# A change to a kernel

A Trainium2 kernel in Tile. Each change is traced through the code before it is run; then its result is given, and at the end why.

## The inputs

The reference program's inputs, by name, type and shape:

~~~text
x: float32 [64, 32, 256]
ctx_512: float32 [64, 257, 64]
L0_xattn_Wq: float32 [256, 256]
L0_xattn_Wkv_expand: float32 [512, 64]
L0_xattn_Wout: float32 [256, 256]
L0_attn_g_norm: float32 [256]
L0_attn_Wq: float32 [256, 2048]
L0_attn_Wkv: float32 [256, 256]
L0_attn_Wout: float32 [2048, 256]
L0_attn_g_out: float32 [256]
L0_ffn_Wr: float32 [16, 256]
L0_ffn_br: float32 [16]
L0_ffn_W1: float32 [1024, 256]
L0_ffn_W2: float32 [256, 1024]
L1_xattn_Wq: float32 [2048, 256]
L1_xattn_w_kc_q: float32 [16, 128, 192]
L1_xattn_w_kc_kv: float32 [16, 128, 64]
L1_xattn_W_qr: float32 [16, 192, 64]
L1_xattn_W_kr: float32 [16, 64, 64]
L1_xattn_Wo: float32 [256, 2048]
L1_attn_Wq: float32 [16, 256, 16]
L1_attn_bq: float32 [16, 16]
L1_attn_Wk: float32 [4, 256, 16]
L1_attn_bk: float32 [4, 16]
L1_attn_Wv: float32 [4, 256, 16]
L1_attn_bv: float32 [4, 16]
L1_ffn_router_w: float32 [256, 8]
L1_ffn_gate_w: float32 [8, 256, 512]
L1_ffn_up_w: float32 [8, 256, 512]
L1_ffn_down_w: float32 [8, 512, 256]
~~~

## The kernel

This version passes the check below. Parts that the changes do not touch are left out, as marked.

~~~python
from contextlib import ExitStack
import concourse.bass as bass
import concourse.tile as tile
from concourse import mybir
from concourse._compat import with_exitstack
F32 = mybir.dt.float32
AF = mybir.ActivationFunctionType
ALU = mybir.AluOpType
AX = mybir.AxisListType
PSUM = bass.MemoryType.PSUM
P = 128
B, S, D = 64, 32, 256
NT = B * S // P
NG = NT // 4
KC = D // P
NKV, DC = 257, 64
NH = 16
NE = 8
HR = 64
MIX = NE // 2
NS = NT + MIX
# ... lines 22 to 36 left out
def perceiver_kernel(ctx: ExitStack, tc: tile.TileContext, a: dict, out: bass.AP):
# ... lines 38 to 188 left out
    def transposed(xn, ps, g, name, gain=None):
        xT = xtp.tile([P, KC, 512], F32, tag="xT", name=f"xT_{name}{g}")
        for k in range(KC):
            tp = ps.tile([P, 512], F32, tag="mm", name=f"tp_{name}{g}_{k}")
# ... lines 193 to 201 left out
    def transposed_part(xn, xT, ps, k, name, tag="mm"):
# ... lines 203 to 220 left out
    def heads_on_partitions(s, ps, t, work, name):
        pt = ps.tile([P, 512], F32, tag="PT", name=f"ptp_{name}{t}")
# ... lines 223 to 283 left out
    def keys_of(g, ps, part):
# ... lines 285 to 288 left out
        for i in range(2 * part, 2 * part + 2):
            kv_ps = ps.tile([P, D], F32, tag="mm", name=f"kvp{g}_{i}")
# ... lines 291 to 309 left out
    def turn_keys(g, ps):
        kv = keys[g]
        kT_ps = ps.tile([P, 512], F32, tag="mm", name=f"kTp{g}")
# ... lines 313 to 317 left out
    with tc.tile_pool(name="wA", bufs=2) as work, tc.tile_pool(
        name="psA", bufs=1, space=PSUM
    ) as ps1, tc.tile_pool(
        name="psA2", bufs=2, space=PSUM
    ) as ps2, tc.manual_schedule(engines={mybir.EngineType.PE}):
# ... lines 323 to 331 left out
        def group(g, part):
# ... lines 333 to 338 left out
            if part == 0:
                feats[g][2] = transposed(lat.pop(g), ps2, g, "a")
            qT, kd, xT = feats[g]
            for o in range(KC):
                osl = slice(o * P, (o + 1) * P)
                if part == 1:
                    q_ps = ps2.tile([P, 512], F32, tag="mm", name=f"qa{g}_{o}")
# ... lines 346 to 350 left out
                if part == 2:
                    k_ps = ps2.tile([P, 512], F32, tag="mm", name=f"ka{g}_{o}")
# ... lines 353 to 366 left out
        def score(t):
            g, i = divmod(t, 4)
            qT, kd, _ = feats[g]
            s_ps = ps1.tile([P, 4, 512], F32, tag="S", name=f"S_a{t}")
# ... lines 371 to 383 left out
        def values(t):
            vd = vals[t] = work.tile([P, 4, 4, 4, NH], F32, tag="vd", name=f"vda{t}", bufs=3)
            v_ps = [ps2.tile([P, 512], F32, tag="mm", name=f"va{t}_{z}") for z in range(2)]
            for jj in range(2):
                for z in range(2):
                    zs = slice(64 * z, 64 * z + 64)
                    for r in range(4):
                        nc.tensor.matmul(
                            v_ps[z][32 * r : 32 * r + 32, jj * D : (jj + 1) * D],
# ... lines 393 to 398 left out
            for z in range(2):
                for jj in range(2):
                    nc.vector.tensor_tensor(
                        vd[:, 2 * z + jj],
                        v_ps[z][:, jj * D : (jj + 1) * D].rearrange(
# ... lines 404 to 408 left out
        def gather(t):
            pT, vd = turned.pop(t), vals.pop(t)
            o_ps = ps1.tile([P, KC, P], F32, tag="o", name=f"oa{t}")
            for j in range(4):
                for c in range(4):
                    p0 = 64 * (c % 2)
                    nc.tensor.matmul(
                        o_ps[p0 : p0 + 64, c // 2, j * S : (j + 1) * S],
                        vd[:, j, c].rearrange("p h d -> p (h d)"),
                        pT[:, c, j * S : (j + 1) * S],
                        start=True,
                        stop=True,
                    )
            oT = ctxo[t] = work.tile([P, KC, P], F32, tag="oT", name=f"oTa{t}")
            nc.scalar.copy(oT, o_ps)
            if 2 <= t < 10:
                z, h4 = divmod(t - 2, 4)
                if z == 0:
                    dst = b_q[:, h4 // 2, (h4 % 2) * 1024 : (h4 % 2) * 1024 + 1024]
                    src = a["b_wq"].rearrange("(k p) o -> p k o", p=P)[
                        :, h4 // 2, (h4 % 2) * 1024 : (h4 % 2) * 1024 + 1024
                    ]
                    nc.gpsimd.tensor_copy(dst[:, 0:1], oT[:, 0, 0:1])
                else:
                    dst = b_o[:, 4 * h4 : 4 * h4 + 4, :]
                    src = a["b_wo"].rearrange("(h p) o -> p h o", p=P)[:, 4 * h4 : 4 * h4 + 4, :]
                    nc.gpsimd.tensor_copy(dst[:, 0, 0:1], oT[:, 0, 0:1])
                nc.sync.dma_start(dst, src)
        def project(t):
            oT = ctxo.pop(t)
            y_ps = ps1.tile([P, D], F32, tag="o", name=f"ya{t}")
# ... lines 440 to 444 left out
        warm = ps2.tile([P, 256], F32, tag="mm", name="warm")
# ... lines 446 to 464 left out
        for t in range(NT + 2):
# ... lines 466 to 471 left out
            if t < NT:
                turned[t] = heads_on_partitions(sc.pop(t), ps1, t, work, "a")
            if t + 1 < NT:
                power(t + 1)
            if 1 <= t <= NT:
                gather(t - 1)
# ... lines 478 to 490 left out
    def choose_turn(g, ps, work):
        xn = choice[g]
        xT = choice[g] = work.tile([P, KC, 512], F32, tag="xTr", name=f"xTr{g}", bufs=1)
        for k in range(KC):
            tp = ps.tile([P, 512], F32, tag="mm", name=f"tpr{g}_{k}")
# ... lines 496 to 501 left out
    def choose_blocks(g, ps, work):
        xT = choice[g]
        lg = work.tile([P, 4, 16], F32, tag="lg", name=f"lgc{g}", bufs=1)
        l_ps = ps.tile([P, 4, 16], F32, tag="mm", name=f"lpc{g}")
# ... lines 506 to 543 left out
    def choose_store(g, ps, work):
        mask = choice.pop(g)[2]
        mT_ps = ps.tile([16, 512], F32, tag="mm", name=f"mTp{g}")
# ... lines 547 to 583 left out
    COUNTS = {
        "tri": ([[1, P]], -1, P),
        "n128": ([[P, NT]], 0, NT),
        "ntile": ([[1, NS]], 0, NS),
        "half": ([[1, NE]], 0, NE),
        "part": ([[0, MIX], [HR, 2]], 0, NE),
# ... lines 590 to 648 left out
    def rotate(t, work):
        ct, rt, na, lb = fetched.pop(t)
# ... lines 651 to 665 left out
    with tc.tile_pool(name="wB", bufs=2) as work, tc.tile_pool(
        name="psB", bufs=1, space=PSUM
    ) as ps1, tc.tile_pool(name="psB2", bufs=2, space=PSUM) as ps2, tc.manual_schedule(
# ... lines 669 to 674 left out
    ):
# ... lines 676 to 680 left out
        def query_part(n_):
# ... lines 682 to 689 left out
            q_ps = ps2.tile([P, 2, 256], F32, tag="mm", name=f"qb{pair}_{h2}")
# ... lines 691 to 711 left out
        def similar(t):
            g, i = divmod(t, 4)
            kT = keys[g][0]
            qT, q2 = queries[t // 2], squares.pop(t)
            s_ps = ps1.tile([P, 512], F32, tag="S", name=f"Sb{t}")
            ss_ps = ps1.tile([P, 512], F32, tag="W", name=f"ssb{t}", bufs=4)
# ... lines 718 to 744 left out
        def share(t):
            pT = sims[t]
            den = ps1.tile([P, 512], F32, tag="W", name=f"denb{t}", bufs=4)
# ... lines 748 to 751 left out
        def gather(t):
            g, i = divmod(t, 4)
            kv, pT = keys[g][1], sims.pop(t)
            oT = ctxo[t] = work.tile([P, NH, P], F32, tag="oT", name=f"oTb{t}", bufs=1)
            av = [ps1.tile([P, 512], F32, tag="W", name=f"avb{t}_{j}", bufs=4) for j in range(4)]
            for j in range(4):
                jsl = slice(j * S, (j + 1) * S)
                nc.tensor.matmul(av[j], kv[jsl, i, P:], pT[jsl, :], start=True, stop=True)
            for j in range(4):
                jsl = slice(j * S, (j + 1) * S)
                avr = av[j].rearrange("p (h q) -> p h q", h=NH)
                if j % 2 == 0:
                    nc.vector.tensor_copy(oT[:, :, jsl], avr)
                else:
                    nc.scalar.copy(oT[:, :, jsl], avr)
        def project(t):
            oT = ctxo.pop(t)
            y_ps = outs[t] = ps1.tile([P, D], F32, tag="y", name=f"yb{t}")
# ... lines 770 to 783 left out
        def norm_out(t):
            y_ps, mv, sd = outs.pop(t)
# ... lines 786 to 804 left out
        for n_ in range(AHEAD):
# ... lines 806 to 827 left out
        ff, late = {}, []
        def ff_late():
            for fn in late:
                fn()
            late.clear()
        def ff_begin():
            ff["xT"] = transposed(ff["xn"], ps2, 0, "c")
        def ff_hidden(f):
            if f == 0:
                ff["h"] = work.tile([P, 8, 512], F32, tag="qT", name="hc0")
            late.append(hidden(0, f, ff["xT"], ff["mb"][f], ff["h"][:, f, :], ps2, "mm"))
        def ff_output(i):
            output(0, [ff["h"][:, f, :] for f in range(8)], i, ps2, "mm")
# ... lines 841 to 850 left out
        for f, (slot, place) in enumerate(
            ((13, 2), (13, 3), (14, 0), (14, 1), (14, 2), (14, 3), (15, 0), (15, 1))
        ):
            at(slot, place, lambda f=f: ff_hidden(f))
        for i, (slot, place) in enumerate(((15, 3), (15, 3), (16, 0), (16, 1))):
# ... lines 856 to 858 left out
        for t in range(NT + 1):
# ... lines 860 to 868 left out
            if t > 0:
                gather(t - 1)
# ... lines 871 to 898 left out
            if t > 2:
                for t_ in {3: (0, 1), NT: (NT - 2, NT - 1)}.get(t, (t - 2,)):
                    nc.gpsimd.tensor_copy(xf[t_][:, D : D + 1], token[:, t_ : t_ + 1])
# ... lines 902 to 910 left out
    with tc.tile_pool(name="wC", bufs=2) as work, tc.tile_pool(
        name="psCh", bufs=2, space=PSUM
    ) as ps_h, tc.tile_pool(name="psC", bufs=2, space=PSUM) as ps2, tc.manual_schedule(
# ... lines 914 to 1067 left out
    with mbw, wd1:
# ... lines 1069 to 1071 left out
        with tc.tile_pool(name="wD", bufs=2) as work, tc.tile_pool(
            name="psD", bufs=1, space=PSUM
        ) as ps1, tc.tile_pool(
            name="psD2", bufs=2, space=PSUM
        ) as ps2, tc.manual_schedule(engines={mybir.EngineType.PE}):
# ... lines 1077 to 1099 left out
            def e_features(g, part, o, ps, tag="mm"):
# ... lines 1101 to 1137 left out
            def query_part(gh, r2):
                if r2 == 0:
                    queries[gh] = work.tile([P, 8, 8, S], F32, tag="qT", name=f"qTd{gh}")
                d_queries(gh, r2, ps1, "mm")
# ... lines 1142 to 1172 left out
            def turn(b):
                pT = work.tile([P, 2, 512], F32, tag="pT", name=f"pTd{b}")
                for c in range(2):
                    pt = ps2.tile([P, 512], F32, tag="PT", name=f"pt{b}_{c}")
# ... lines 1177 to 1187 left out
                o_ps = ps1.tile([P, 256], F32, tag="o", name=f"od{b}")
                del probs[b]
                probsT[b] = pT, o_ps
            def gather(b):
                t, j = divmod(b, 4)
                if j == 0:
                    ctxo[t] = work.tile([P, 8, P], F32, tag="co", name=f"co{t}")
                (ct, na), (pT, o_ps) = rot[t], probsT.pop(b)
                for c in range(2):
                    for hh in range(2):
                        nc.tensor.matmul(
                            o_ps[64 * hh : 64 * hh + 64, :],
                            na[:, j, c, :],
                            pT[:, c, hh * 256 : (hh + 1) * 256],
                            start=(c == 0),
                            stop=(c == 1),
                        )
                nc.vector.tensor_scalar(
                    ctxo[t][:, :, j * S : (j + 1) * S],
                    o_ps.rearrange("p (r q) -> p r q", r=8),
                    ct[:, j, NKV - 1 : NKV],
                    None,
                    ALU.add,
                )
            def project(t):
                co = ctxo.pop(t)
                y_ps = ps1.tile([P, D], F32, tag="mm", name=f"yd{t}")
# ... lines 1215 to 1222 left out
            for g in range(1, NG):
# ... lines 1224 to 1227 left out
                def half(k, g=g):
                    if k == 0:
                        latT[g] = xtp.tile([P, KC, 512], F32, tag="xT", name=f"xT_d{g}")
                    transposed_part(lat[g], latT[g], ps1, k, f"d{g}")
# ... lines 1232 to 1239 left out
            for z, b_ in enumerate((51, 55, 56, 58, 59)):
                steps[b_] = lambda z=z: (
                    transposed_part(lat["e"], feats[0][2], ps1, z, "e0")
                    if z < KC
                    else e_features(0, z // KC, z % KC, ps1)
                )
            for b in range(NB + 2):
# ... lines 1247 to 1250 left out
                if 1 <= b <= NB:
                    gather(b - 1)
# ... lines 1253 to 1293 left out
    pieces = iter([(e, n_, h) for e in range(NE) for n_ in range(3) for h in range(2)])
    def load_piece():
        e, n_, h = next(pieces, (None,) * 3)
# ... lines 1297 to 1312 left out
    slots = w1.tile([P, NT], mybir.dt.uint32, name="slots")
    ROUTED = ((0, 1, 2, 3),) + tuple((t, t + 1) for t in range(4, NT, 2))
# ... lines 1315 to 1318 left out
    def route_stats(t):
        ts = next(ts for ts in ROUTED if t in ts)
        if t == ts[0]:
            rows[ts] = sm(f"lnf_{t}", [P, 4, 2])
        stats(rows[ts][:, t - ts[0], :], xs[t], f"f{t}")
        if t == ts[-1]:
            route_scale(ts)
    def route_scale(ts):
        n_ = len(ts)
# ... lines 1328 to 1335 left out
    def route_norm(ts):
        sc2, rows[ts] = rows[ts], []
        for i, t in enumerate(ts):
            y = xnp.tile([P, D], F32, tag="xn", name=f"xn_f{t}")
            nc.scalar.activation(
                y, xs[t], AF.Identity, scale=sc2[:, i, 0:1], bias=sc2[:, i, 1:2]
            )
            rows[ts].append(y)
    def route_turn(ts, work, ps, tags):
        n_ = len(ts)
# ... lines 1346 to 1359 left out
    def route(ts, ps, tag):
        n_, t0 = len(ts), ts[0]
        xT = rows.pop(ts)[1]
        l_ps = ps.tile([P, n_, NE], F32, tag=tag, name=f"lpf{t0}")
        for i in range(n_):
            for k in range(KC):
                nc.tensor.matmul(
                    l_ps[:, i, :],
                    xT[:, k, i * P : (i + 1) * P],
                    f_r[:, k, :],
                    start=(k == 0),
                    stop=(k == KC - 1),
                )
        rt = sm(f"rtf_{t0}", [P, n_, NE])
        nc.scalar.activation(rt, l_ps, AF.Exp, scale=-1.0)
        nc.vector.tensor_scalar_add(rt, rt, 1.0)
        nc.vector.reciprocal(rt, rt)
        mx = sm(f"mxf_{t0}", [P, n_])
        nc.vector.tensor_reduce(mx, rt, AX.X, ALU.max)
        nc.vector.tensor_tensor(rt, rt, bc(mx, 2, NE), ALU.is_equal)
        nc.vector.tensor_tensor(rt, rt, bc(desc[:, 0:NE], 1, n_), ALU.mult)
        m2 = sm(f"m2f_{t0}", [P, n_])
        nc.vector.tensor_reduce(m2, rt, AX.X, ALU.max)
        nc.vector.tensor_tensor(oh[:, t0 : t0 + n_, :], rt, bc(m2, 2, NE), ALU.is_equal)
        for i, t in enumerate(ts):
            nc.vector.tensor_add(cum[:, t + 1, :], cum[:, t, :], oh[:, t, :])
            nc.gpsimd.tensor_scalar(xf[t][:, D + 1 : D + 2], mx[:, i : i + 1], 0.5, None, ALU.mult)
    def heat(bank, n_):
        for _ in range(n_):
            nc.tensor.matmul(bank, ident, cst[:, 0:512], start=True, stop=True)
    def places(ts, ps, tag, idle=0):
        n_ = len(ts)
        gs = slice(ts[0], ts[0] + n_)
        bank = ps.tile([P, 512], F32, tag=tag, name=f"rank{ts[0]}")
        heat(bank, idle)
        rank = bank[:, 0 : n_ * NE]
        nc.tensor.matmul(
            rank, tri, oh[:, gs, :].rearrange("p t e -> p (t e)"), start=True, stop=False
        )
        nc.tensor.matmul(
            rank, one, cum[:, gs, :].rearrange("p t e -> p (t e)"), start=False, stop=True
        )
        sl = sm(f"slr_{ts[0]}", [P, n_, NE])
        nc.vector.tensor_tensor(
            sl, rank.rearrange("p (t e) -> p t e", e=NE), bc(base, 1, n_), ALU.add
        )
        nc.vector.tensor_tensor(sl, sl, oh[:, gs, :], ALU.mult)
        slf = sm(f"slf_{ts[0]}", [P, n_])
        nc.vector.tensor_reduce(slf, sl, AX.X, ALU.add)
        for i, t in enumerate(ts):
            place[t] = slf[:, i : i + 1]
    def send(t):
        nc.vector.tensor_copy(slots[:, t : t + 1], place.pop(t))
        d = nc.gpsimd.indirect_dma_start(
            out=srt,
            out_offset=bass.IndirectOffsetOnAxis(ap=slots[:, t : t + 1], axis=0),
            in_=xf[t],
            in_offset=None,
        ).ins
# ... lines 1419 to 1427 stand in the diff
        n = FIRST[z + 1] - FIRST[z]
        cnt = ps.tile([P, NE], F32, tag=tag, name=f"cnt{n_tok}")
        nc.tensor.matmul(cnt, one, cum[:, n_tok, :], start=True, stop=True)
        n_t = w1.tile([P, NE, NT], F32, tag="n_t", name=f"n_t{n_tok}")
        nc.vector.tensor_tensor(
            n_t, bc(cnt, 2, NT), bc(n128h if last else n128e, 1, NE), ALU.is_gt
        )
        if last:
            rows_n = w1.tile([P, NE], F32, name="rows_n")
            nc.vector.tensor_copy(rows_n, cnt)
            kept.update(cnt=rows_n)
        left = w1.tile([P, NE], F32, tag="left", name=f"left{n_tok}")
        nc.vector.tensor_reduce(left, n_t, AX.X, ALU.add)
        if z:
            nc.vector.tensor_sub(left, left, done)
        upto = w1.tile([P, NE], F32, tag="upto", name=f"upto{n_tok}")
        nc.vector.tensor_tensor_scan(upto, one[:, 0:NE], left, 0.0, ALU.mult, ALU.add)
        te = w1.tile([P, n, L], F32, tag="te", name=f"te{n_tok}")
        nc.vector.tensor_tensor(
            te, bc(ntile[:, 0:n], 2, L), bc(upto[:, 0:L], 1, n), ALU.is_ge
        )
        kept.update(z=z, n=n, left=left, upto=upto, te=te)
    def give_rows():
        z, n, left, te = (kept[k] for k in ("z", "n", "left", "te"))
        L = NE - 1
        tef = w1.tile([P, n], F32, tag="tef", name=f"tef{z}")
        nc.vector.tensor_reduce(tef, te, AX.X, ALU.add)
        tei = w1.tile([P, n], I32, name=f"tei{z}")
        nc.vector.tensor_scalar_mul(tef, tef, float(FE))
        nc.vector.tensor_copy(tei, tef)
        step = w1.tile([P, L], F32, tag="step", name=f"step{z}")
        if z:
            nc.vector.tensor_sub(step, jumps, left[:, 0:L])
        else:
            nc.vector.tensor_scalar(step, left[:, 0:L], -1.0, float(NT), ALU.mult, ALU.add)
        nc.vector.tensor_tensor(te, te, bc(step, 1, n), ALU.mult)
        row = w1.tile([P, n], F32, tag="row", name=f"row{z}")
        nc.vector.tensor_reduce(row, te, AX.X, ALU.add)
        nc.vector.tensor_add(row, row, ntile[:, 0:n])
        if z:
            nc.vector.tensor_scalar(row, row, done[:, 0:1], float(P), ALU.add, ALU.mult)
        else:
            nc.vector.tensor_scalar_mul(row, row, float(P))
        rowi = w1.tile([P, n], I32, name=f"rowi{z}")
        nc.vector.tensor_copy(rowi, row)
        kept.update(row=row, tef=tef)
        return rowi, tei
    def give_done():
        L = NE - 1
        n, left, upto = (kept[k] for k in ("n", "left", "upto"))
        nc.vector.tensor_scalar(upto, upto, float(n), 0.0, ALU.subtract, ALU.max)
        nc.vector.tensor_sub(left, left, upto)
        nc.vector.tensor_scalar_max(left, left, 0.0)
        nc.vector.tensor_add(done, done, left)
        nc.vector.tensor_sub(jumps, done[:, 1:NE], done[:, 0:L])
        nc.vector.tensor_scalar_add(jumps, jumps, float(NT))
    kept = {}
    def give_halves():
        L = NE - 1
        cnt, left, upto, row, tef = (kept.pop(z) for z in ("cnt", "left", "upto", "row", "tef"))
# ... lines 1488 to 1499 left out
        vec_.tensor_scalar(over, upto[:, L:NE], float(FULL), 0.0, ALU.subtract, ALU.max)
# ... lines 1501 to 1510 left out
        e_f, r_f = tab("h_ef", [P, MIX, 2]), tab("h_rf", [P, MIX, 2])
        vec_.tensor_scalar_mul(e_f, bc(tef[:, FULL:], 2, 2), 1.0 / FE)
        vec_.tensor_tensor(
            r_f,
            bc(row[:, FULL:], 2, 2),
# ... lines 1516 to 1530 left out
    with tc.tile_pool(name="wE", bufs=2) as work, tc.tile_pool(
        name="psE", bufs=1, space=PSUM
    ) as ps1, tc.manual_schedule(
# ... lines 1534 to 1538 left out
    ):
        ps2 = ps1
# ... lines 1541 to 1566 left out
        def values(t):
            g, i = divmod(t, 4)
            v_ps = ps1.tile([P, 4, DC], F32, tag="v", name=f"ve{t}")
            for j in range(4):
                for k in range(KC):
                    for r in range(4):
                        nc.tensor.matmul(
                            v_ps[32 * r : 32 * r + 32, j, :],
                            feats[g][2][:, k, i * P + j * S : i * P + (j + 1) * S],
                            e_v[:, k, :],
                            start=(k == 0),
                            stop=(k == KC - 1),
                        )
            return v_ps
        def place_values(t, v_ps):
            for r in range(4):
                rs = slice(32 * r, 32 * r + 32)
                dst = vd[t % 3][rs].rearrange("p j c h d -> p (j c) h d")[:, :, r, :NH]
                src = v_ps[rs].rearrange("p j (c d) -> p (j c) d", c=4)
                if r == 0:
                    nc.vector.tensor_copy(dst, src)
                else:
                    nc.scalar.copy(dst, src)
        def gather(t):
            pT = turned.pop(t)
            o_ps = ps1.tile([P, NH, NH + 1], F32, tag="o", name=f"oe{t}")
            for c in range(4):
                for j in range(4):
                    nc.tensor.matmul(
                        o_ps[j * S : (j + 1) * S, 4 * c : 4 * c + 4, :],
                        pT[:, c, j * S : (j + 1) * S],
                        vd[t % 3][:, j, c].rearrange("p h d -> p (h d)"),
                        start=True,
                        stop=True,
                    )
            ri = sm(f"ri_e{t}", [P, NH])
            nc.vector.reciprocal(ri, o_ps[:, :, NH])
            on = work.tile([P, D], F32, tag="on", name=f"one{t}", bufs=1)
            nc.vector.tensor_tensor(
                on.rearrange("p (h d) -> p h d", h=NH), o_ps[:, :, :NH], bc(ri, 2, 16), ALU.mult
            )
            nc.gpsimd.tensor_tensor(xs[t], xs[t], on, ALU.add)
        R = ROUTED
        steps_n = {6: R[0], 8: R[1], 10: R[2], 11: R[3]}
        steps_r = {7: R[0], 9: R[1], 11: R[2], 12: R[3]}
        steps_p = {8: R[0], 10: R[1], 11: R[2], 12: R[3]}
        sends = {9: (0, 1), 10: (2, 3), 11: (4, 5), 12: (6, 7)}
        def router_parts(t):
            fns = []
            if t in steps_r:
                fns.append(lambda: route(steps_r[t], ps2, "mm"))
            if t in (11, 12):
                fns += 2 * [lambda: None]
            if t in steps_p:
                fns.append(lambda: places(steps_p[t], ps2, "mm", idle=int(t > 10)))
            return fns
        landed = mybir.DependencyInfo(mybir.DependencyClass.Sync, mybir.DependencyReason.DATA)
        rows_of, made = {}, {}
        table = {}
# ... lines 1626 to 1632 stand in the diff
            loads.append(ld)
        def load_rows(j):
            z = level(j)
            r = work.tile([P, DP], F32, tag="r", name=f"r{j}", bufs=7)
            if j < NS - MIX:
                row = nc.sync.value_load(
                    table[z][0][0:1, j - FIRST[z] : j - FIRST[z] + 1], min_val=0, max_val=NR - P
                )
                after_sends(nc.sync.dma_start(r, srt[bass.ds(row, P), :]).ins)
            else:
                for h in range(2):
                    m_ = 2 * (j - NS + MIX) + h
                    row = nc.sync.value_load(
                        table["h"][0][0:1, m_ : m_ + 1], min_val=0, max_val=NR - HR
                    )
                    after_sends(
                        nc.sync.dma_start(
                            r[HR * h : HR * h + HR, :], srt[bass.ds(row, HR), :]
                        ).ins
                    )
            rows_of[j] = [r]
        def load_other(j, kinds):
            m_ = 2 * (j - NS + MIX) + 1
            e = nc.sync.value_load(table["h"][1][0:1, m_ : m_ + 1], min_val=0, max_val=NE - 1)
            for n_ in kinds:
                key, k_ = (("f_wg", 2), ("f_wu", 2), ("f_wd", 4))[n_]
                wb = wfp.tile([P, 1024], F32, tag=f"w{n_}", name=f"w{n_}_{j}")
                other[j, n_] = wb
                nc.sync.dma_start(
                    wb.rearrange("p (k i) -> p k i", k=k_),
                    a[key][bass.ds(e, 1)].rearrange("e (k p) i -> p (e k) i", p=P),
                )
        def rows_norm(j):
            r = rows_of[j][0]
            xn = work.tile([P, D], F32, tag="xn", name=f"xns{j}")
# ... lines 1668 to 1674 stand in the diff
            for j_ in range(len(rowsT), min(j, NS)):
                rows_turn(j_, tag)
        def rows_turn(j, tag=None):
            rowsT.append(j)
            xn = rows_of[j].pop()
            tp = ps1.tile([P, KC, P], F32, tag=tag or next(banks), name=f"tps{j}")
            for k in range(KC):
                nc.tensor.transpose(tp[:, k, :], xn[:, k * P : (k + 1) * P], ident)
            xT = work.tile([P, KC, P], F32, tag="xTs", name=f"xTs{j}")
            nc.scalar.copy(xT, tp)
            rows_of[j].append(xT)
        SHARED = 6
        ff_ps, ff_h, other = {}, {}, {}
        gone, normed, rowsT = [], [], []
        def loads_to(j):
            for j_ in range(len(rows_of) + len(gone), min(j, NS)):
                load_rows(j_)
        def norms_to(j):
            for j_ in range(len(normed), min(j, NS)):
                normed.append(j_)
                rows_norm(j_)
        def gate_up_banks(j):
            s_ps = ps_s.tile([P, 4, 512], F32, tag="S", name=f"gus{j}")
            return s_ps[:, 0, :], s_ps[:, 1, :]
        ff_banks = [gate_up_banks]
        def gu_banks():
            s_banks.close()
            ps_gu = s_banks.enter_context(tc.tile_pool(name="psF", bufs=2, space=PSUM))
            ff_banks.append(
                lambda j: [ps_gu.tile([P, 512], F32, tag=z, name=f"{z}s{j}") for z in "gu"]
            )
        def products(j, out_, xT, parts_):
            n_ = out_.shape[-1]
            for k, (c, col) in enumerate(parts_):
                dyn = fw[:, bass.ds(made[j] + col, n_)]
                if j < NS - MIX:
                    runs = [(slice(0, P), dyn)]
                else:
                    runs = [
                        (slice(0, HR), dyn),
                        (slice(HR, P), other[j, col // 1024][:, col % 1024 : col % 1024 + n_]),
                    ]
                for rs, w_ in runs:
                    nc.tensor.matmul(
                        out_[rs, :],
                        xT[:, c, rs],
                        w_,
                        start=(k == 0),
                        stop=(k == len(parts_) - 1),
                    )
        def gate(j):
            z = level(j)
            if j < NS - MIX:
                at_ = table[z][1][0:1, j - FIRST[z] : j - FIRST[z] + 1]
            else:
                m_ = 2 * (j - NS + MIX)
                at_ = table["h"][2][0:1, m_ : m_ + 1]
            made[j] = nc.tensor.value_load(at_, min_val=0, max_val=(NE - 1) * FE)
            ff_ps[j] = ff_banks[-1](j)
            products(j, ff_ps[j][0], rows_of[j][2], [(k, k * 512) for k in range(KC)])
        def up(j):
            products(j, ff_ps[j][1], rows_of[j][2], [(k, 1024 + k * 512) for k in range(KC)])
        def hidden_of(j):
            g_ps, u_ps = ff_ps.pop(j)
            if j < SHARED:
                ff_h[j] = e_w.tile([P, KC, 512], F32, tag="qT", name=f"hs{j}")
                h = ff_h[j][:, 0, :]
            else:
                h = ff_h[j] = work.tile([P, 512], F32, tag="s", name=f"hs{j}")
            nc.scalar.activation(h, g_ps, AF.Tanh, scale=0.5)
            nc.vector.scalar_tensor_tensor(h, h, 1.0, g_ps, ALU.add, ALU.mult)
            nc.vector.tensor_tensor(h, h, u_ps, ALU.mult)
        def turn_hidden(j, tag=None):
            both = j < SHARED
            h = ff_h[j][:, 0, :] if both else ff_h[j]
            tp = ps1.tile([P, 4, P], F32, tag=tag or next(banks), name=f"tph{j}")
            for c in range(4):
                nc.tensor.transpose(tp[:, c, :], h[:, c * P : (c + 1) * P], ident)
            if both:
                hT = ff_h[j][:, 1, :].rearrange("p (c q) -> p c q", c=4)
            else:
                hT = work.tile([P, 4, P], F32, tag="pT", name=f"hTs{j}")
            nc.scalar.copy(hT, tp)
            ff_h[j] = hT
        def down(j, tag=None):
            hT = ff_h.pop(j)
            r, ti, _ = rows_of.pop(j)
            gone.append(j)
            y_ps = ps1.tile([P, D], F32, tag=tag or next(banks), name=f"ys{j}")
            products(j, y_ps, hT, [(c, 2048 + c * D) for c in range(4)])
            del made[j]
            o = work.tile([P, D], F32, tag="o", name=f"os{j}", bufs=3)
            nc.vector.scalar_tensor_tensor(
                o, y_ps, r[:, D + 1 : D + 2], r[:, :D], ALU.mult, ALU.add
            )
            nc.gpsimd.indirect_dma_start(
                out=out,
                out_offset=bass.IndirectOffsetOnAxis(ap=ti, axis=0),
                in_=o,
                in_offset=None,
                bounds_check=B * S - 1,
                oob_is_err=False,
            )
        p12, p14 = ROUTED[-2], ROUTED[-1]
        def turn_routed(ts, tag=None):
            route_turn(ts, work, ps1, (tag or next(banks),))
        def scatter(ts, tag=None):
            places(ts, ps1, tag or next(banks))
            for t in ts:
                send(t)
        v_ps = {}
        score(0)
        v_ps[0] = values(0)
        e_group_start(1)
        for k in range(KC):
            transposed_part(lat[1], feats[1][2], ps1, k, "e1", ("mm", "o")[k])
        score(1)
        power(0)
        place_values(0, v_ps.pop(0))
        for o in range(KC):
            e_features(1, 1, o, ps1, ("mm", "o")[o])
        for t in range(NT - 3):
            parts = group(t // 4 + 1, t % 4) if t > 1 else []
            parts += router_parts(t)
            if t > 0:
                score(t + 1, idle=int(t > 10))
            load_piece()
            if t < 9:
                load_piece()
            if t in steps_n and t % 4 > 0:
                route_norm(steps_n[t])
            for t_ in sends.get(t, ())[:1]:
                send(t_)
            for fn in parts[:1]:
                fn()
            if t > 0:
                gather(t - 1)
            load_piece()
            for t_ in sends.get(t, ())[1:]:
                send(t_)
            for fn in parts[1:2]:
                fn()
            if t in steps_n and t % 4 == 0:
                route_norm(steps_n[t])
            v_ps[t + 1] = values(t + 1)
            for fn in parts[2:3]:
# ... lines 1821 to 1831 stand in the diff
                bias((t + 1) // 4 + 1, t % 4 == 0)
            if 0 < t:
                route_stats(t - 1)
            load_piece()
        def turned_of(t):
            turned[t] = heads_on_partitions(sc.pop(t), ps1, t, work, "e")
        p10 = ROUTED[-3]
        t = NT - 3
        for t_ in R[3]:
            send(t_)
        give_count(EARLY[0], ps1, "mm")
        score(t + 1, idle=1)
        give_table()
        loads_to(FIRST[1])
        route_norm(p10)
        gather(t - 1)
        v_ps[t + 1] = values(t + 1)
        power(t + 1)
        turn_routed(p10, "mm")
        turned_of(t)
        place_values(t + 1, v_ps.pop(t + 1))
        route_stats(t - 1)
        give_done()
        t = NT - 2
        score(t + 1, idle=1)
        route(p10, ps1, "mm")
        gather(t - 1)
        v_ps[t + 1] = values(t + 1)
        power(t + 1)
# ... lines 1861 to 1930 stand in the diff
            SHARED + 4: [(M_ + 1, range(3))],
            M_: [(M_ + 2, (0, 1))],
            M_ + 1: [(M_ + 3, (0, 1)), (M_ + 2, (2,))],
            M_ + 2: [(M_ + 3, (2,))],
        }
        for j in range(5, NS + 1):
            if j < NS:
                gate(j)
            if j < NS:
                up(j)
                hidden_of(j)
            turn_rows_to(j + 2)
            down(j - 1)
            if j < NS:
                turn_hidden(j)
            if j > NS - MIX - 2:
                turn_rows_to(j + 3)
            if j == SHARED:
                we0.close()
# ... lines 1950 to 1956 stand in the diff
def _constants(np):
    c = np.zeros((P, C_N), np.float32)
    p = np.arange(P)
    c[:, C_ID : C_ID + P] = np.eye(P)
    c[:, C_BLK : C_BLK + P] = (p[:, None] // S) == (p[None, :] // S)
    c[:, C_M8 : C_M8 + 8] = (p[:, None] // 16) == np.arange(8)
    c[:, C_M4 : C_M4 + 4] = (p[:, None] // S) == np.arange(4)
    c[:, C_CAUS : C_CAUS + S] = np.where(np.arange(S) <= (p[:, None] % S), 0.0, NEG)
    c[:, C_DESC : C_DESC + 16] = 16.0 - np.arange(16)
    f = np.float32
    inv = f(1.0) / np.power(f(10000.0), np.arange(0, DC, 2, dtype=f) / f(DC), dtype=f)
    fr = np.arange(NKV, dtype=f)[:, None] * inv[None, :]
    sin = np.repeat(np.sin(fr), 2, axis=-1)
    cos = np.repeat(np.cos(fr), 2, axis=-1)
    sin[:, : DC // 2] *= -1
    order = _key_order(np)
    c[:, C_COST : C_COST + NKV] = np.tile(cos[order].T, (2, 1))
    c[:, C_SINT : C_SINT + NKV] = np.tile(sin[order].T, (2, 1))
    pad = np.zeros((1, DC), f)
    c[:86, C_COSN : C_COSN + 192] = np.concatenate([cos, pad]).reshape(86, 192)
    c[:86, C_SINN : C_SINN + 192] = np.concatenate([sin, pad]).reshape(86, 192)
    sel = np.zeros((16, 1024), np.float32)
    sel[np.arange(1024) // 64, np.arange(1024)] = 1.0
    return c, sel
def _key_order(np):
    return np.concatenate([np.arange(c, NKV, 3) for c in range(3)])
def kernel(**inputs):
    import numpy as np
    import concourse.bacc as _bacc
    from concourse.bass_utils import run_bass_kernel_spmd as _run
    i = {k: np.asarray(v) for k, v in inputs.items()}
    ctx = i["ctx_512"]
    consts, sel = _constants(np)
    dt = i["x"].dtype
    vecs = np.zeros((P, V_N), dt)
    vecs[:, V_GOUT : V_GOUT + D] = i["L0_attn_g_out"][None, :]
    vecs[:, V_BR : V_BR + 16] = i["L0_ffn_br"][None, :]
    vecs[:, V_BV : V_BV + DC] = i["L1_attn_bv"].reshape(1, DC)
    vecs[:, V_GN : V_GN + KC] = i["L0_attn_g_norm"].reshape(KC, P).T
    vecs[:, V_BQ : V_BQ + KC] = i["L1_attn_bq"].reshape(KC, P).T
    vecs[:, V_BK : V_BK + KC] = np.repeat(i["L1_attn_bk"], 4, axis=0).reshape(KC, P).T
    ctxn = np.zeros((B, NKV + 1, DC), dt)
    ctxn[:, :NKV] = ctx
    arrays = {
        "consts": consts,
        "sel": sel,
        "vecs": vecs,
        "x": i["x"].reshape(B * S, D),
        "ctxa": ctx[:, :S, :].transpose(2, 0, 1).reshape(DC, B * S),
        "ctxT": ctx[:, _key_order(np), :].transpose(2, 0, 1),
        "ctxN": ctxn,
        "a_wqT": i["L0_xattn_Wq"].T,
        "a_wkvT": i["L0_xattn_Wkv_expand"].T,
        "a_woT": i["L0_xattn_Wout"].T,
        "b_wq": i["L0_attn_Wq"],
# ... lines 2012 to 2040 left out
~~~

## The check

Each version is built for the chip and then run in the instruction-level simulator with its race detector on. The run must end, and the outputs must be finite and agree with the reference within bounds. A version can fail by a data race, a semaphore race, a deadlock, NaN or inf, wrong values, a read of memory that it has not written, or a refusal by the build. The simulator fills memory that was never written with NaN and refuses most reads of bytes that still belong to an earlier tile. Tile gives a tile its slot at its first write; tiles of one tag take their slots in the order in which the code first writes them, while other ready work may be reordered; a deadlock over slots is found when the kernel is built.

## Change 1, to the kernel above

~~~diff
--- before.py
+++ after.py
@@ -1419,9 +1419,9 @@
         for e in sent + loads:
             tc.declare_no_dep(d, e.name, reason="rows of different tokens")
         sent.append(d)
-    EARLY = (10, 12, 14, NT)
-    FIRST = [0] + [(P * n_ - NE * (P - 1) + P - 1) // P for n_ in EARLY[:3]] + [NS]
-    FULL = NS - MIX - FIRST[3]
+    EARLY = (10, 12, NT)
+    FIRST = [0] + [(P * n_ - NE * (P - 1) + P - 1) // P for n_ in EARLY[:2]] + [NS]
+    FULL = NS - MIX - FIRST[2]
     def give_count(n_tok, ps, tag):
         L = NE - 1
         last, z = n_tok == NT, EARLY.index(n_tok)
@@ -1626,7 +1626,7 @@
         def give_table():
             table[kept["z"]] = give_rows()
         def level(j):
-            return sum(j >= f for f in FIRST[1:4])
+            return sum(j >= f for f in FIRST[1:-1])
         def after_sends(ld):
             for d in sent:
                 tc.add_manual_dep(ld, d.name, landed, reason="rows of any token")
@@ -1668,7 +1668,7 @@
             nc.vector.tensor_scalar(
                 xn, r[:, :D], r[:, D + 2 : D + 3], r[:, D + 3 : D + 4], ALU.mult, ALU.add
             )
-            ti = work.tile([P, 1], mybir.dt.uint32, tag="ti", name=f"ti{j}", bufs=4)
+            ti = work.tile([P, 1], mybir.dt.uint32, tag="ti", name=f"ti{j}", bufs=6)
             nc.vector.tensor_copy(ti, r[:, D : D + 1])
             rows_of[j] += [ti, xn]
         def turn_rows_to(j, tag=None):
@@ -1821,11 +1821,15 @@
                 fn()
             power(t + 1)
             turned[t] = heads_on_partitions(sc.pop(t), ps1, t, work, "e")
-            place_values(t + 1, v_ps.pop(t + 1))
+            late = t < NT - 5
+            if not late:
+                place_values(t + 1, v_ps.pop(t + 1))
             for fn in parts[3:]:
                 fn()
             if t in steps_n:
                 route_turn(steps_n[t], work, ps2, ("mm", "o"))
+            if late:
+                place_values(t + 1, v_ps.pop(t + 1))
             load_piece()
             norm(t // 4 + 2, t % 4, "e", mvs, lat)
             if t % 4 in (0, 3) and 0 < (t + 1) // 4 < NG - 1:
@@ -1861,70 +1865,71 @@
         turned_of(t)
         norms_to(1)
         rows_turn(0, "mm")
-        scatter(p10, "o")
+        places(p10, ps1, "o")
+        for t_ in p10:
+            send(t_)
+        give_count(EARLY[1], ps1, "PT")
         place_values(t + 1, v_ps.pop(t + 1))
+        route_stats(t - 1)
         gate(0)
         up(0)
-        route_stats(t - 1)
+        give_table()
+        loads_to(FIRST[2])
+        norms_to(3)
         hidden_of(0)
-        norms_to(2)
         t = NT - 1
         gu_banks()
         turned_of(t)
         gather(t - 1)
-        turn_hidden(0, "mm")
-        rows_turn(1, "v")
         route_norm(p12)
+        turn_rows_to(2, "mm")
+        turn_rows_to(3, "v")
+        gather(t)
+        turn_hidden(0, "PT")
+        route_stats(t - 1)
+        route_stats(t)
         gate(1)
-        give_count(EARLY[1], ps1, "o")
-        turn_routed(p12, "PT")
+        give_done()
+        turn_routed(p12, "mm")
         up(1)
         hidden_of(1)
+        route_norm(p14)
+        route(p12, ps1, "v")
+        norms_to(5)
+        down(0, "o")
+        turn_hidden(1, "PT")
+        places(p12, ps1, "mm")
+        for t_ in p12:
+            send(t_)
+        turn_routed(p14, "v")
+        gate(2)
+        route(p14, ps1, "PT")
+        up(2)
+        turn_rows_to(4, "mm")
+        turn_rows_to(5, "v")
+        hidden_of(2)
+        places(p14, ps1, "o")
+        for t_ in p14:
+            send(t_)
+        give_count(NT, ps1, "PT")
+        down(1, "mm")
+        turn_hidden(2, "v")
         give_table()
-        loads_to(FIRST[2])
-        down(0, "mm")
-        route_stats(t - 1)
-        route(p12, ps1, "v")
-        turn_hidden(1, "PT")
-        norms_to(3)
-        give_done()
-        gather(t)
-        rows_turn(2, "mm")
-        scatter(p12, "v")
-        route_stats(t)
-        gate(2)
-        up(2)
-        hidden_of(2)
-        down(1, "PT")
-        route_norm(p14)
-        turn_hidden(2, "mm")
-        norms_to(4)
-        turn_rows_to(4, "v")
-        turn_routed(p14, "o")
-        give_count(EARLY[2], ps1, "PT")
-        banks = iter(("mm", "v", "o", "PT") * 99)
+        loads_to(FIRST[2] + 4)
+        banks = iter(("o", "PT", "mm", "v") * 99)
         gate(3)
-        route(p14, ps1, next(banks))
         up(3)
         hidden_of(3)
-        give_table()
-        loads_to(FIRST[3])
         down(2)
-        scatter(p14)
         turn_hidden(3)
-        give_done()
-        norms_to(5)
-        turn_rows_to(5)
         gate(4)
-        give_count(NT, ps1, next(banks))
         up(4)
         hidden_of(4)
+        norms_to(6)
+        turn_rows_to(6)
         down(3)
-        give_table()
-        loads_to(FIRST[3] + 3)
         turn_hidden(4)
         norms_to(7)
-        turn_rows_to(6)
         M_ = NS - MIX
         others = {
             SHARED + 2: [(M_, range(3))],
@@ -1950,7 +1955,7 @@
                 wfp = ctx.enter_context(tc.tile_pool(name="wfp", bufs=2, side="right"))
                 table["h"] = give_halves()
             loads_to(j + 6)
-            norms_to(j + 4 if j > 6 else j + 3)
+            norms_to(j + 4)
             for j_, kinds in others.get(j, ()):
                 load_other(j_, kinds)
         s_banks.close()
~~~

### Trace

1. Hunks in order.
- H1: `EARLY` drops 14, so there are three levels; `FIRST` and `FULL` are re-indexed. It touches `table[z]`, `n`, `te`, `done`, `jumps`.
- H2: `level` sums over `FIRST[1:-1]`.
- H3: tag `ti` goes from 4 to 6 slots.
- H4: `place_values(t + 1)` moves behind `route_turn` for t < 11; PSUM tags `v`, `mm`, `o`, and `vd`.
- H5: the tail is reordered; PSUM tags `mm`, `v`, `o`, `PT`, `g`, `u`; SBUF tags `r` (7), `xn` (2), `xTs` (2), `ti`, `pT`, `qT`, `s`, `o`; scatters into `srt`.
- H6: the last loop calls `norms_to(j + 4)` on every trip.

2. Constants. NT=16, NS=20, MIX=4. `(128n - 1016 + 127)//128` gives 391//128=3, 647//128=5, 903//128=7. Old `FIRST` is [0,3,5,7,20] with FULL=9; new is [0,3,5,20] with FULL=16-5=11 and last n=15. `tef[:, FULL:]` has 15-11=4=MIX columns, as the `[P, MIX, 2]` tables need. `level` uses [3,5]: j=0..2 give 0, 3..4 give 1, 5..19 give 2. `ntile[:, 0:15]` fits NS=20. Full tiles number 3+2+11=16 as before, so the mixed slots start at the same position; the body of `give_halves` is partly left out.

3. Is the count for level 1 complete? `give_count(12)` reads `cum[:, 12]`, written by `route(p10)` (tiles 10, 11) earlier in t=14. `done` is level 0's, from `give_done()` at t=13. `send(10)`, `send(11)` come before `loads_to(5)`, so `after_sends` lists them. With 1536 tokens in 8 experts the started tiles number at least 12, but `is_gt` against `n128e` is built in lines left out; the threshold and the pair (12, 5) are unchanged.

4. The `give_*` sequence. `give_count(12)`, `give_table()`, `give_done()`, `give_count(NT)`, `give_table()`: `kept` still holds level 1's `left`/`upto` at `give_done`, and `done` is updated before level 2 subtracts it. `give_count(NT)` reads `cum[:, 16]` after `route(p14)`. All sends, including 14 and 15, precede `loads_to(9)`, so those loads wait on every scatter.

5. Routing chain. `route_stats(13)` (t=14, `t - 1`) completes p12's scale after `gather(13)`; `route_stats(12)` ran at t=13. Then come `route_norm(p12)`, `turn_routed(p12)`, `route(p12)`, `places(p12)`. `route_stats(14)`, `route_stats(15)` follow `gather(14)` and `gather(15)`, then norm, turn, route, places for p14. `route(p12)` precedes `route(p14)`, so `cum[:, 14]` is written before it is read. `route_norm(p14)` takes `xnp` slots after `turn_routed(p12)` has been issued, and p12's `xT` is read by `route(p12)` before `turn_routed(p14)`. Row columns D+2, D+3 are written in lines left out, before each send in this call order if they belong to `route_scale`.

6. Tag `xn` in `work`, 2 slots. xn0 is turned by `rows_turn(0)`. `norms_to(3)` writes xn1, xn2; their turns come at `turn_rows_to(2)`, `(3)`. `norms_to(5)` writes xn3, xn4 after both. `turn_rows_to(4)`, `(5)` free them. `norms_to(6)` writes xn5, turned at once; `norms_to(7)` writes xn6. Trip j=5: `turn_rows_to(7)` turns 6, then `norms_to(9)` writes xn7, xn8 into two free slots. j=6 turns 7 and writes xn9; j=7 turns 8 and writes xn10. Never more than two are live.

7. Tag `xTs`, 2 slots; xT_j is last read by `up(j)`. xT0 is freed by `up(0)`; xT1, xT2 are written next. `up(1)` frees xT1. After `up(2)`, `turn_rows_to(4)` and `(5)` write xT3, xT4 into two free slots. xT5 follows `up(4)`. In the loop, j=5 writes xT6 after `up(5)`. At j=15, `turn_rows_to(17)` then `(18)` leave xT16, xT17 live, after `up(15)`; rows 17 were normed at j=14 by `norms_to(18)`. Two slots suffice.

8. Tag `ti`, 6 slots, freed by the scatter in `down`. At `norms_to(5)` ti0..4 are live before `down(0)`: five. At `norms_to(6)`, downs 0..2 are done: ti3..5. At j=5, `down(4)` is done and ti5..8 are live: four. Growth is two tiny slots.

9. Tag `r`, 7 slots, freed in `down`. `loads_to(5)` holds r0..4. `loads_to(9)` comes after `down(0)` and `down(1)`: r2..r8 is exactly seven; r7 takes r0's slot and r8 takes r1's, whose `scalar_tensor_tensor` is issued earlier and depends on no later sync instruction. j=5: downs 0..4 are done, `loads_to(11)` leaves r5..10, six. `norms_to(9)` reads r8, loaded. `len(rows_of) + len(gone)` counts correctly.

10. Hidden tiles. h0 and h1 (tag `qT` in `e_w`, pool declaration left out) are live together at `hidden_of(1)`; `down(0)` precedes `hidden_of(2)`, `down(1)` precedes `hidden_of(3)`. The old order also held two, so the peak does not rise. `gather(14)` precedes `gather(15)`, both `pT` turned already; `turned_of(15)` before `gather(14)` keeps two `pT` live in a 2-slot pool. `place_values(15)` precedes `gather(15)`.

11. Single-slot PSUM tags in the tail. Each tile in `mm`, `o` and `PT` is written by TensorE and drained by the same helper: `cnt` in `PT` is read by `is_gt` (and `rows_n`), `rank` by `sl`, `tp` by `nc.scalar.copy`, `y_ps` by the `scalar_tensor_tensor`. `v_ps[15]` in `v` outlives its helper. Between `values(15)` and `place_values(15)` the printed calls use `mm`, `o`, `PT`, never `v`. `give_count(12, "PT")` follows `turned_of(14)`, whose drain depends on nothing later. `g`, `u` have 2 slots and are consumed by `hidden_of`. `gate(0)` uses the `S` tile after `power(15)`; `hidden_of(0)` is issued before `gu_banks()` closes that pool. `banks` is defined before the first untagged `down(2)`; all earlier calls pass tags.

12. H4. For t=0..10 `place_values(t + 1)` follows `parts[3:]` and `route_turn`. Does anything take `v` meanwhile? `route`, `places` use `mm`, `route_turn` uses `("mm", "o")`; the tags of `group`'s parts are left out. It writes `vd[(t+1) % 3]`, last read by `gather(t-2)` on the previous trip and next read by `gather(t+1)` at trip t+2. t=0 writes vd[1], t=10 writes vd[2]; t=11, 12 use the old position. `values(t + 2)` on the next trip gets `v` after this copy. Exactly one of the two branches pops `v_ps`.

13. Registers. `value_load` values: `made[j]` live count reaches two at `gate(1)` before `down(0)` and two at `gate(2)` before `down(1)`. `loads_to(9)` issues four row loads, against three before, each consumed by its own DMA.

14. `give_halves` at j=6 pops `cnt`, `left`, `upto`, `row`, `tef`, all set by the last level. `load_rows(16)` first occurs at j=11, long after `table["h"]` exists. `table[2]` exists before `gate(5)` and `load_rows(5)`.

15. Weighing. No slot count is exceeded, every load from `srt` is placed after the scatters it needs, and the indices follow the new `FIRST`. The riskiest new access is the load of r8 into r1's slot with all seven `r` slots in use; `down(1, "mm")` standing before `loads_to(FIRST[2] + 4)` closes it. The remaining risk is a build-time slot cycle through manual engine order or pools left out. The version is expected to pass.

Verdict before the run: it passes the check (chance of passing: 77 in 100).

### Result

The version passed the check.

## Why change 1 passed

A near version deadlocked:

~~~text
DeadlockException: Deadlock detected!
Tile ti4_11686 (needed by I-11687, InstTensorCopy from kernel.py::1672) is waiting for a slot of tag 'ti' of pool 'wE' (bufs=4); all of that tag's slots are held by ti0_11421, ti1_11523, ti2_11527, ti3_11682.
Tile tps3_11762 (needed by I-11763, InstMatmult from kernel.py::1682) is waiting for a slot of tag 'mm' of pool 'psE' (bufs=1); all of that tag's slots are held by rank12_11704.
If the tiles on a line above must be live at the same time, raise bufs= for their tag or give some of them another tag.
  line 2042, in kernel: with tile.TileContext(nc) as tc:
~~~

From that version to this one:

~~~diff
--- before.py
+++ after.py
@@ -1669,5 +1669,5 @@
                 xn, r[:, :D], r[:, D + 2 : D + 3], r[:, D + 3 : D + 4], ALU.mult, ALU.add
             )
-            ti = work.tile([P, 1], mybir.dt.uint32, tag="ti", name=f"ti{j}", bufs=4)
+            ti = work.tile([P, 1], mybir.dt.uint32, tag="ti", name=f"ti{j}", bufs=6)
             nc.vector.tensor_copy(ti, r[:, D : D + 1])
             rows_of[j] += [ti, xn]
~~~

The weak point was the slot count of tag `ti`. The rule comes from the code and the message: `ti{j}` takes a slot at `nc.vector.tensor_copy(ti, r[:, D : D + 1])` in `rows_norm`, and its last reader is the `indirect_dma_start` in `down(j)`. The new tail calls `norms_to(5)` before `down(0, "o")`, so ti0 to ti4 are live together, five tiles. `bufs=6` covers them; no run with five slots is shown. Afterwards the peak is four: `norms_to(j + 4)` follows `down(j - 1)`. The old order called `down(0, "mm")` before `norms_to(3)` and peaked at four, so `bufs=4` held there.

The near version kept `bufs=4`. The message shows `ti4_11686` waiting while ti0 to ti3 hold every slot. Freeing ti0 needs `o`, which `down(0)` writes with a VectorE `scalar_tensor_tensor` issued after the blocked copy. VectorE is likely held in program order by this phase's `tc.manual_schedule(`, whose engine list is left out. The second line fits that: `tps3_11762` waits for `mm`, held by `rank12_11704`, whose reader in `places` is also a later VectorE instruction. The build found the cycle, so no program was produced.

On a chip. No chip run of this version is shown, and a pass in the simulator leaves that open.

The trace in hindsight. Step 8 decided it: "ti0..4 are live before `down(0)`: five" matches the message, four holders and one waiter. Step 15 ranked the r8 load riskiest; its count of seven holds, but the only fault a run shows lies at `ti`. Steps 3 (`n128e`), 5 (columns D+2, D+3), 10 (`e_w` slots, the `pT` tag of `turned_of`) and 12 (tags in `group`) rested on left-out lines. The pass settles, for the build and for this run's inputs in the simulator only, that these places hold and that the slot cycle left open in step 15 does not arise.

To carry over. When a reorder moves a producer such as `norms_to` ahead of the call that frees its tiles, count the live tiles of every tag it allocates, small index tiles included, at the new peak and compare with `bufs`.
